# A change to a kernel

A Trainium2 kernel in raw Bass. Each change is traced through the code before it is run; then its result is given, and at the end why.

## The inputs

From the reference program:

~~~python
kernel_name = 'mk_sandwich_d4_jaxref_r8_18dee2'
~~~

The reference program's inputs, by name, type and shape:

~~~text
L0_attn_x: float32 [8, 256, 128]
L0_attn_qkv_w: float32 [128, 384]
L0_attn_qkv_b: float32 [384]
L0_attn_out_w: float32 [128, 128]
L0_attn_out_b: float32 [128]
L0_ffn_sg: float32 [352, 128]
L0_ffn_su: float32 [352, 128]
L0_ffn_sd: float32 [128, 352]
L0_ffn_rg: float32 [7, 352, 128]
L0_ffn_ru: float32 [7, 352, 128]
L0_ffn_rd: float32 [7, 128, 352]
L0_ffn_wr: float32 [7, 128]
L0_ffn_rb: float32 [7]
L1_attn_w_qkv: float32 [128, 384]
L1_attn_w_out: float32 [128, 128]
L1_attn_b_out: float32 [128]
L1_ffn_Wp1: float32 [128, 128]
L1_ffn_bp1: float32 [128]
L1_ffn_Wp2: float32 [128, 8]
L1_ffn_bp2: float32 [8]
L1_ffn_W1: float32 [8, 128, 256]
L1_ffn_b1: float32 [8, 256]
L1_ffn_W2: float32 [8, 256, 128]
L1_ffn_b2: float32 [8, 128]
L1_ffn_Wo: float32 [128, 128]
L1_ffn_bo: float32 [128]
L2_attn_Wq: float32 [128, 1024]
L2_attn_Wk: float32 [128, 256]
L2_attn_Wv: float32 [128, 256]
L2_attn_Wpost: float32 [1024, 128]
L2_ffn_Wp1: float32 [128, 128]
L2_ffn_bp1: float32 [128]
L2_ffn_Wp2: float32 [128, 8]
L2_ffn_bp2: float32 [8]
L2_ffn_W1: float32 [8, 128, 256]
L2_ffn_b1: float32 [8, 256]
L2_ffn_W2: float32 [8, 256, 128]
L2_ffn_b2: float32 [8, 128]
L2_ffn_Wo: float32 [128, 128]
L2_ffn_bo: float32 [128]
L3_attn_Wq: float32 [128, 128]
L3_attn_Wk: float32 [128, 128]
L3_attn_Wv: float32 [128, 128]
L3_attn_Wo: float32 [128, 128]
L3_ffn_centroid: float32 [8, 128]
L3_ffn_Wg: float32 [8, 128, 342]
L3_ffn_bg: float32 [8, 342]
L3_ffn_W1: float32 [8, 128, 342]
L3_ffn_b1: float32 [8, 342]
L3_ffn_W2: float32 [8, 342, 128]
L3_ffn_b2: float32 [8, 128]
~~~

## The kernel

This version passes the check below. Parts that the changes do not touch are left out, as marked.

~~~python
from contextlib import ExitStack
import math
import numpy as np
import concourse.bass as bass
from concourse import mybir
F32 = mybir.dt.float32
F32R = mybir.dt.float32r
U32 = mybir.dt.uint32
I32 = mybir.dt.int32
BF16 = mybir.dt.bfloat16
ALU = mybir.AluOpType
ACT = mybir.ActivationFunctionType
AX = mybir.AxisListType.X
P = 128
# ... lines 15 to 17 left out
TILES = SEQS * T
# ... lines 19 to 27 left out
NE = 8
F_EXP = {0: 352, 3: 342}
FC = 3
RT = 4
RUN = RT * P
RUNS = TILES // RT
DEPTH = 2
class Signal:
    def __init__(self, sem, per):
        self.sem, self.per = sem, per
    def credit(self, eng):
        eng.sem_inc(self.sem, DEPTH * self.per)
# ... lines 40 to 42 left out
def own_wait(eng, sem):
    eng.sem_inc(sem, 1)
# ... lines 45 to 65 left out
def issue(part):
    for _ in part:
        pass
# ... lines 69 to 102 left out
        self.ps = ctx.enter_context(nc.psum_tensor(f"{name}_banks", [P, 8, BANK], F32))
# ... lines 104 to 122 left out
class Norm:
    def __init__(self, st, name, n):
        self.n = n
        self.waited = st.dve_waited
        self.stats = st.sb(f"{name}_stats", [P, n, 6])
# ... lines 128 to 133 left out
    def moments(self, nc, dve, chain, src):
        for j in range(self.n):
            last = nc.vector.bn_stats(self.stats[:, j, :], src(j))
# ... lines 137 to 139 left out
        for j in range(self.n):
            last = nc.vector.bn_aggr(self.mean_var[:, j, :], self.stats[:, j, :])
# ... lines 142 to 152 left out
def add_normed(nc, dve, chain, norm, i, x, tile0, f):
    dve.wait_ge(norm.rstd_ready.sem, norm.rstd_ready.at(i, 1))
    for j in range(norm.n):
        last = norm.apply(nc, j, f[:, j, :], f[:, j, :])
    last.then_inc(chain.next(), 1)
    dve.wait_ge(chain.sem, chain.so_far())
    for j in range(norm.n):
        last = nc.vector.tensor_tensor(x[:, tile0 + j, :], x[:, tile0 + j, :], f[:, j, :], ALU.add)
# ... lines 161 to 169 left out
class Ahead:
    def __init__(self, nc, st, g, n):
        self.nc, self.st, self.g, self.n, self.a = nc, st, g, n, g.ahead
        self.stats_done, self.mv_done, self.var_ready, self.rstd_ready, self.y_done = (st.sem(f"ahead_{k}") for k in (
            "stats_done", "mv_done", "var_ready", "rstd_ready", "y_done"))
    def stats(self, dve, some):
        for t in some:
            self.nc.vector.bn_stats(self.a["stats"][:, t, :], self.g.x[:, t, :]).then_inc(self.stats_done, 1)
    def variance(self, dve):
        dve.wait_ge(self.stats_done, self.n)
        own_wait(dve, self.st.dve_waited)
        for t in range(self.n):
            last = self.nc.vector.bn_aggr(self.a["mv"][:, t, :], self.a["stats"][:, t, :])
# ... lines 183 to 207 left out
class Selected:
    def __init__(self, nc, st, g, key, done, y, yT, hT, rT, f, t, banks, turn_banks=2, nav_banks=2,
# ... lines 210 to 223 left out
        self.stats = {k: st.sb(f"s_{k}_stats", [P, SEQS, T, 6]) for k in ("in", "out")}
# ... lines 225 to 227 left out
        (self.bo_ready, self.in_var, self.in_rstd, self.y_ready, self.yb_ready, self.yT_ps,
# ... lines 229 to 247 left out
    def in_stats(self, dve, i):
        dve.wait_ge(self.done, i + 1)
        for j in range(T):
            last = self.nc.vector.bn_stats(self.stats["in"][:, i, j, :], self.x[:, i * T + j, :])
        last.then_inc(self.in_stats_done, 1)
    def in_variance(self, dve, k):
# ... lines 254 to 256 left out
        for i in of:
            for j in range(T):
                last = self.nc.vector.bn_aggr(self.mv["in"][:, i, j, :], self.stats["in"][:, i, j, :])
# ... lines 260 to 268 left out
    def normed(self, dve, i):
        k = [i in of for of in self.together].index(True)
        dve.wait_ge(self.in_rstd, k + 1)
# ... lines 272 to 292 left out
    def out_stats(self, dve, i):
        dve.wait_ge(self.f_ready, i + 1)
        for j in range(T):
            last = self.nc.vector.bn_stats(self.stats["out"][:, i, j, :], self.f[i % 4][:, j, :])
        last.then_inc(self.out_stats_done, 1)
    def out_moments(self, dve, i):
        dve.wait_ge(self.out_stats_done, i + 1)
        own_wait(dve, self.st.dve_waited)
        for j in range(T):
            last = self.nc.vector.bn_aggr(self.mv["out"][:, i, j, :], self.stats["out"][:, i, j, :])
# ... lines 303 to 314 left out
    def in_power(self, pool, k):
# ... lines 316 to 318 left out
        self.nc.gpsimd.tensor_tensor(self.rstd["in"][:, some, :], self.var["in"][:, some, :],
                                     self.g.minus_half[:, 0:len(of) * T].rearrange("p (i t) -> p i t", t=T),
                                     ALU.pow).then_inc(self.in_rstd, 1)
# ... lines 322 to 361 left out
    def turned(self, pe, i):
        pe.wait_ge(self.y_ready, i + 1)
        before = i + 1 - self.turn_banks if i < SEQS - 1 else i
        if before > 0:
            pe.wait_ge(self.yT_ready, before)
        for j in range(T):
            last = self.nc.tensor.transpose(self.turn_bank(i)[:, j * P:(j + 1) * P], self.y[i][:, j, :], self.g.ident[:, :])
# ... lines 369 to 409 left out
def attention8(nc, g, layer, key, prefetch=None, background=None, spare=None, ffn_key=None, experts_dram=None,
# ... lines 411 to 420 left out
    with ExitStack() as ctx:
        st = Stage(nc, ctx, f"a{layer}")
        ps = st.ps
# ... lines 424 to 428 left out
        y = [g.ahead["y"][:, k * T:(k + 1) * T, :] for k in range(2)]
# ... lines 430 to 445 left out
        stats = {k: st.sb(f"{k}_stats", [P, SEQS, T, 6]) for k in ("in", "out")}
# ... lines 447 to 451 left out
        (in_var, in_rstd, y_ready, yT_ps, yT_ready, qk_ps, cos_ready, rot_ps, rot_ready, qk_ready, hi_ready, lo_ready, v_ps,
         v_ready, stack_ps, stack_ready) = (st.sem(n) for n in (
             "in_var", "in_rstd", "y_ready", "yT_ps", "yT_ready", "qk_ps", "cos_ready", "rot_ps", "rot_ready", "qk_ready",
# ... lines 455 to 460 left out
        ahead = Ahead(nc, st, g, RT if causal else T)
# ... lines 462 to 521 left out
        def _(pool):
# ... lines 523 to 545 left out
            def step(s, u):
# ... lines 547 to 555 left out
                if u == DI + 2 and i0 == 0 and rope:
                    pool.sem_inc(in_rstd, 1)
                elif u == (1 if causal else DI + 2) and i0 in valid:
                    pool.wait_ge(in_var, i0 + 1)
                    nc.gpsimd.tensor_tensor(rstd["in"][:, i0, :], var["in"][:, i0, :], g.minus_half[:, 0:T],
                                            ALU.pow).then_inc(in_rstd, 1)
# ... lines 562 to 596 left out
            for s in range(SLOTS):
                for u in range(S):
# ... lines 599 to 601 left out
                    if causal and s == LASTS + 4 and u == MP:
                        ahead.power(pool)
            pool.wait_ge(x_done, SEQS)
            if ffn_key:
# ... lines 606 to 608 left out
                for i in range(1, SEQS):
                    ffn.out_power(pool, i)
                    ffn.residual(pool, i - 1)
                    if i == 5:
                        ahead.power(pool)
# ... lines 614 to 618 left out
        def _(dve):
            def operands():
# ... lines 621 to 623 left out
                if causal:
                    dve.wait_ge(g.loaded["first"], 32)
                    nc.vector.tensor_copy(masks[:, :, :], g.masks[:, 0:1, :])
                    nc.vector.tensor_copy(ident16[:, :], g.ident[:, :]).then_inc(masks_ready, 1)
            def row_stats(k, i, src):
                for j in range(T):
                    last = nc.vector.bn_stats(stats[k][:, i, j, :], src(j))
                last.then_inc(stats_ready[k], 1)
            def variance(k, i, done):
                dve.wait_ge(stats_ready[k], i + 1)
                own_wait(dve, st.dve_waited)
                for j in range(T):
                    last = nc.vector.bn_aggr(mv[k][:, i, j, :], stats[k][:, i, j, :])
# ... lines 637 to 662 left out
            def step(s, u):
# ... lines 664 to 711 left out
                if u == DY and i0 in valid and (causal or i0):
                    dve.wait_ge(in_rstd, i0 + 1)
# ... lines 714 to 782 left out
            if rope:
                dve.sem_inc(y_ready, 1)
                dve.sem_inc(stats_ready["in"], 1)
                dve.sem_inc(in_var, 1)
                operands()
            for s in range(SLOTS):
                for u in range(S):
# ... lines 790 to 792 left out
                    if causal and s == LASTS + 4 and u == MP:
                        dve.wait_ge(x_done, RT // T)
                        ahead.stats(dve, range(RT))
                        ahead.variance(dve)
            if causal:
                dve.wait_ge(ahead.var_ready, 1)
            if ffn_key:
# ... lines 800 to 806 left out
                for i in range(2, SEQS):
# ... lines 808 to 811 left out
                    if i == 5:
                        ahead.stats(dve, range(T))
                    if i == 6:
                        ahead.variance(dve)
                ffn.out_moments(dve, LASTS)
                ffn.added(dve, LASTS - 1)
                ahead.normed(dve)
                ffn.added(dve, LASTS)
                dve.wait_ge(ahead.y_done, 1)
# ... lines 821 to 955 left out
        def _(pe):
# ... lines 957 to 959 left out
            def busy(n, bank):
                for _ in range(n):
                    mm(ps[:, bank, 0:P], g.ident[:, :], g.ident[:, :], start=True, stop=True)
# ... lines 963 to 1069 left out
            def row_maxima(i, h):
                pe.wait_ge(rowmax_ready, S * i + (h + 1) * HS)
                j = 2 * pair(i, h)
                for t in range(T):
                    last = nc.tensor.transpose(ps[0:2 * NG, h, t * P:(t + 1) * P], rowmax[i % 2][:, t, HG * j:HG * j + 2 * HG],
                                               g.ident[:, :])
                last.then_inc(max_ps, 1)
            def step(s, u):
                ip, i1, i2, i3 = s - 1, s - 2, s - 3, s - 4
                scores(i1, i2, u)
                if u == 0 and ip in valid:
# ... lines 1081 to 1083 left out
                    for t in range(T):
                        last = nc.tensor.transpose(ps[:, 0, t * P:(t + 1) * P], y[ip % 2][:, t, :], g.ident[:, :])
# ... lines 1086 to 1145 left out
                if u == MO and i3 in valid:
# ... lines 1147 to 1149 left out
                    for t in range(T):
                        last = nc.tensor.transpose(ps[:, 7, t * P:(t + 1) * P], cx[:, t, :], g.ident[:, :])
# ... lines 1152 to 1250 left out
    if n < NE:
        w |= {"last_gu_hi": sb("last_gu_hi", [P, width]), "last_gu_lo": sb("last_gu_lo", [P, width]),
              "last_down": sb("last_down", [P, FC, 2, P]), "raw_gu": sb("raw_gu", [P, width], F32),
              "raw_down": sb("raw_down", [P, FC, P], F32)}
    else:
        w["last_row"] = sb("last_row", [P, n, width], F32)
    w["offset"], w["bytes"], w["gu_hi_bytes"] = offset, nc.sbuf_base - offset, 4 * n * width
    w["loaded"] = ctx.enter_context(nc.semaphore(f"e{layer}_loaded"))
    w["parts"] = (16 if n < NE else 32) + 16 * FC
    return w
def weight_parts(w, layer, e):
    if e is None or (type(e) is int and e == ROUTED[layer]):
        return w["last_gu_hi"][:, :], w["last_gu_lo"][:, :], w["last_down"][:, :, :, :]
    return w["gu_hi"][:, e, :], w["gu_lo"][:, e, :], w["down"][:, e, :, :, :]
def raw_parts(w, layer, e):
    r = ROWS_DOWN[layer] - 2 * P
    if e == ROUTED[layer]:
        return w["raw_gu"][:, :], w["raw_down"][:, 0:2, :], w["raw_down"][0:r, 2, :]
    return (w["gu_lo"][:, e, :].bitcast(F32), w["down"][:, e, 0:2, 1, :].bitcast(F32),
            w["down"][0:r, e, 2, 1, :].bitcast(F32))
MOE = {
    0: [("router", NE), ("logit_bias", NE), ("iota", NE)],
    3: [("router", NE), ("iota", NE)],
}
MIX = [("wqk", 2 * P), ("wv", P), ("wo", P), ("blocks", P)]
ROUTED = {0: NE - 1, 3: NE}
TOKENS = TILES * P
FIRST_SHARED = 10
ROW = P + 2
def blocks_of(layer):
    return (2 * TOKENS + ROUTED[layer] * (P - 1)) // P
def early_blocks(layer):
    return -((ROUTED[layer] * (P - 1) - TOKENS) // P)
def dispatch_rows(layer):
    return ROUTED[layer] * TOKENS + P
def fill_rows(eng, g, layer, part, parts, done):
    n = dispatch_rows(layer) // P
    a, b = n * part // parts, n * (part + 1) // parts
# ... lines 1289 to 1295 stand in the diff
              "slot", ("score", 2), ("norm", 3), "slot", ("gap", 2), ("one_hot", 2), "slot", ("spot", 2), ("share", 2),
              ("send", 2), ("router", 3), "slot", ("score", 3), "slot", ("gap", 3), ("one_hot", 3), "slot",
              ("spot", 3), ("share", 3), ("send", 3), "slot", ("map", 0)]
    slots = iter(range(-2, W + 2))
    return [("slot", next(slots)) if e == "slot" else e for e in events] + [("slot", s) for s in slots]
def mixed_events(W):
    less = {("c_stats", 0): [0], ("c_stats", 1): [1], ("c_norm", 1): [2], ("c_scores", 0): [3], ("c_stats", 2): [4],
            ("stats", 0): [5], ("norm", 1): [6], ("stats", 2): [7]}
    highs = {("c_norm", 0): [0, 1], ("c_zn", 0): [2, 3], ("norm", 0): [4, 5], ("norm", 1): [6], ("norm", 2): [7]}
    splits = {("c_norm", 1): [0, 1], ("c_shift", 0): [2, 3], ("c_shift", 1): [4], ("c_shift", 2): [5], ("norm", 2): [6],
              ("c_shift", 3): [7]}
    def with_weights(e):
        return ([e] + [("high", s) for s in highs.get(e, [])] + [("split", s) for s in splits.get(e, [])]
                + [("less_last", s) for s in less.get(e, [])])
    events = with_weights(("c_stats", 0)) + with_weights(("c_norm", 0))
    for k in range(RUNS + 3):
        a, b, c, d = k, k - 1, k - 2, k - 3
        step = [("c_shift", c), ("c_res", c), ("c_scores", b), ("c_proj", a), ("stats", c), ("send", d - 1, 3),
                ("one_hot", d), ("c_zn", b), ("gap", d), ("ranked", d), ("norm", c), ("routed", d), ("early", d),
                ("send", d, 0), ("c_stats", a + 1), ("c_out", b), ("send", d, 1), ("router", c), ("c_norm", a + 1),
                ("score", c), ("send", d, 2)]
        ranked = [("spot", d), ("share", d)]
        for e in step:
            if 0 <= e[1] < RUNS and e[0] in ("ranked", "routed"):
                events += ranked if (e[0] == "ranked") == (d == RUNS // 2) else []
            elif 0 <= e[1] < RUNS and (e[0] != "early" or d == RUNS // 2):
                events += with_weights(e)
    events += [("send", RUNS - 1, 3)]
    events.remove(("gap", RUNS - 1))
    at = events.index(("spot", RUNS - 1)) + 1
    events = events[:at] + [("slot", -2), ("slot", -1), ("gap", RUNS - 1)] + events[at:]
    return events + [("map", 0)] + [("slot", s) for s in range(W + 2)]
def experts(nc, g, layer, key, w, mix=None, out=None):
    width = F_EXP[layer]
    by_distance = layer == 3
    SCALE = float(D8) ** -0.5
    rows_of = [P, P, width - 2 * P]
    down_rows_of = [P, P, ROWS_DOWN[layer] - 2 * P]
# ... lines 1334 to 1340 left out
    with ExitStack() as ctx:
        st = Stage(nc, ctx, f"m{layer}")
        ps = st.ps
# ... lines 1344 to 1351 left out
        score = [st.sb(f"score{k}", [P, RT, NE]) for k in range(2)]
# ... lines 1353 to 1365 left out
        before = st.sb("before", [P, NE, NE])
# ... lines 1367 to 1385 left out
        stats = {k: st.sb(f"{k}_stats", [P, TILES, 6]) for k in kinds}
# ... lines 1387 to 1389 left out
        if by_distance:
# ... lines 1391 to 1399 left out
            cy, cyT = flat[3][:, 0:RUN], flat[3][:, RUN:2 * RUN]
# ... lines 1401 to 1405 left out
        (tables_ready, places_ready, region_ready, hi_ready, split_ready, in_var, in_rstd, y_ready, copied, yT_ps,
         yT_ready, router_ps, score_ready, top_ready, gap_ready, th_ready, share_ready, one_hot_ready, rank_ps, spot_ready,
         idx_ready, early_map, late_map) = (st.sem(n) for n in (
             "tables_ready", "places_ready", "region_ready", "hi_ready", "split_ready", "in_var",
             "in_rstd", "y_ready", "copied", "yT_ps", "yT_ready", "router_ps", "score_ready", "top_ready", "gap_ready",
# ... lines 1411 to 1419 left out
        ahead = Ahead(nc, st, g, T)
# ... lines 1421 to 1424 left out
        if by_distance:
            dist_ready, c2_ready, c2_ps, less_ready, stored = (st.sem(n) for n in (
                "dist_ready", "c2_ready", "c2_ps", "less_ready", "stored"))
            (c_in_var, c_in_rstd, c_y_ready, c_yT_ps, c_yT_ready, c_qk_ps, c_qk_ready, c_v_ps, c_v_ready, c_z_ps,
             c_top_ready, c_exp_ready, c_zn_ready, c_cx_ps, c_cx_ready, c_out_ps, c_out_var, c_out_rstd, c_shift_ready,
             c_f_ready, c_x_done) = (st.sem(n) for n in (
                 "c_in_var", "c_in_rstd", "c_y_ready", "c_yT_ps", "c_yT_ready", "c_qk_ps", "c_qk_ready", "c_v_ps",
# ... lines 1432 to 1442 left out
        W = len(work)
        first_early, first_late = work.index(("routed", 0)), work.index(("routed", EARLY))
        events = mixed_events(W) if by_distance else shared_first_events(W)
        events += [("combine", 0), ("combine", 1), ("shift", 0), ("combine", 2), ("shift", 1), ("combine", 3),
                   ("shift", 2), ("residual", 0), ("residual", 1), ("ahead", 0), ("shift", 3), ("ahead_power", 0),
# ... lines 1448 to 1495 left out
        def _(pool):
# ... lines 1497 to 1526 left out
                                             result[b % RB][:, :], None, bounds_check=2 * TOKENS - 1,
                                             oob_is_err=False).then_inc(result_sent[b % RB], 16)
                if b == NB - 1:
                    pool.drain()
            for kind, r, *t in events:
                if kind == "c_stats" and r == 0:
                    pool.sem_inc(c_in_rstd, 1)
                elif kind == "c_stats":
                    power("c_in", r, c_in_var, c_in_rstd)
                if kind == "c_out":
                    power("c_out", r, c_out_var, c_out_rstd)
                if kind == "stats" and r == 0 and not by_distance:
                    pool.sem_inc(in_rstd, 1)
                elif kind == "stats":
                    power("in", r, in_var, in_rstd)
                if kind == "ahead_power" and not by_distance:
                    ahead.power(pool)
                if kind == "score" and by_distance:
                    pool.wait_ge(top_ready, r + 1)
                    if r >= 2:
                        pool.wait_ge(gap_ready, r - 1)
                    nc.gpsimd.tensor_tensor(dist[r % 2][:, :, :], top[r % 2][:, :, 0:2],
                                            g.plus_half[:, 0:2 * RT].rearrange("p (t c) -> p t c", t=RT),
                                            ALU.pow).then_inc(dist_ready, 1)
                if kind == "send":
                    send(r, t if t else range(RT))
                if kind == "slot" and routed(r - 2) is not None:
                    send_result(r - 2)
                if kind == "combine":
                    if not by_distance:
                        pool.wait_ge(parts_loaded[r], 32)
                        a = parts[r]
                        nc.gpsimd.tensor_tensor(a[:, 0, :, :], a[:, 0, :, :], a[:, 1, :, :], ALU.add).then_inc(sum_ready, 1)
                if kind == "shift":
                    power("out", r, out_var, out_rstd)
            pool.wait_ge(x_done, RUNS + 1)
        @block.vector
        def _(dve):
# ... lines 1565 to 1570 stand in the diff
                dve.wait_ge(c2_ps, 1)
                nc.vector.tensor_copy(c2[:, NE:2 * NE], c2_sum).then_inc(c2_ready, 1)
                dve.wait_ge(c2_ready, 3)
            else:
                nc.vector.memset(ps[:, 5, 2 * P:3 * P], 0.0).then_inc(hidden_ones, 1)
            def tables():
                dve.wait_ge(tables_ready, 1)
                nc.vector.tensor_copy(limit_f[:, :], limit[:, :])
                nc.vector.tensor_copy(number_f[:, :], number[:, :])
                io = at["iota"]
                nc.vector.tensor_tensor(before[:, :, :], io.rearrange("p (e o) -> p e o", o=1).to_broadcast([P, NE, NE]),
                                        io.rearrange("p (o e) -> p o e", o=1).to_broadcast([P, NE, NE]), ALU.is_ge)
                for k in range(2):
                    last = nc.vector.tensor_copy(yrow[k][:, :, P:P + 1].rearrange("p t o -> p (t o)").bitcast(I32),
                                                 place[:, k, :])
                last.then_inc(places_ready, 1)
                if by_distance:
                    nc.vector.memset(yrow[1][:, :, P - 1:P], 1.0)
            def moments(k, r, src, done):
                for j in range(RT):
                    last = nc.vector.bn_stats(stats[k][:, r * RT + j, :], src(j))
                steps.after(last)
                steps.wait(dve)
                own_wait(dve, st.dve_waited)
                for j in range(RT):
                    last = nc.vector.bn_aggr(mv[k][:, r * RT + j, :], stats[k][:, r * RT + j, :])
                steps.after(last)
                steps.wait(dve)
                nc.vector.tensor_scalar(var[k][:, tiles(r)], mv[k][:, tiles(r), 1], EPS, None, ALU.add).then_inc(done, 1)
            def centred(k, j, r, o):
                t = r * RT + j
                m, s = (g.ahead["mv"], g.ahead["rstd"]) if r == 0 and not by_distance else (mv[k], rstd[k])
                return nc.vector.tensor_scalar(o, x[:, t, :], m[:, t, 0:1], s[:, t:t + 1], ALU.subtract, ALU.mult)
            def less_last(e):
                dve.wait_ge(w["loaded"], w["parts"])
                raw_gu, _, _ = raw_parts(w, layer, e)
                nc.vector.tensor_tensor(raw_gu, raw_gu, w["last_row"][:, e, :], ALU.subtract).then_inc(less_ready, 1)
            def split(e):
                r = down_rows_of[2]
                dve.wait_ge(hi_ready, e + 1)
                gu_hi, gu_lo, down = weights(e)
                raw_gu, raw_full, raw_rest = raw_parts(w, layer, e)
                nc.vector.tensor_tensor(gu_lo, raw_gu, gu_hi.bitcast(F32), ALU.subtract)
                nc.vector.tensor_tensor(down[:, 0:2, 1, :], raw_full, down[:, 0:2, 0, :].bitcast(F32), ALU.subtract)
                nc.vector.tensor_tensor(down[0:r, 2, 1, :], raw_rest, down[0:r, 2, 0, :].bitcast(F32),
                                        ALU.subtract).then_inc(split_ready, 1)
            def channel_norm(r):
                dve.wait_ge(c_in_rstd, r + 1)
                if r >= 1:
                    dve.wait_ge(c_yT_ps, r)
                for j in range(RT):
                    last = centred("c_in", j, r, cy[:, j * P:(j + 1) * P])
                last.then_inc(c_y_ready, 1)
            def channel_scores(r):
                dve.wait_ge(c_z_ps, r + 1)
                steps.after(nc.vector.tensor_tensor(
                    cz[:, :, :], ps[:, 4, 0:2 * P].rearrange("p (s q) -> p s q", s=2),
                    cat["blocks"].rearrange("p (o q) -> p o q", o=1).to_broadcast([P, 2, P]), ALU.add))
                steps.wait(dve)
                steps.after(nc.vector.reduce_max(ctop[:, :], cz[:, :, :], AX))
                steps.wait(dve)
                nc.vector.tensor_scalar(cneg[:, :], ctop[:, :], -SCALE, None, ALU.mult).then_inc(c_top_ready, 1)
            def channel_weights(r):
                dve.wait_ge(c_exp_ready, r + 1)
                steps.after(nc.vector.reciprocal(crecip[:, :], ctotal[:, :]))
                steps.wait(dve)
                if r >= 1:
                    dve.wait_ge(c_cx_ps, r)
                for s in range(2):
                    last = nc.vector.tensor_scalar(czn[:, s, :], cz_exp[:, s, :], crecip[:, s:s + 1], None, ALU.mult)
                last.then_inc(c_zn_ready, 1)
            def shifts(k, r, o, ready, done):
                dve.wait_ge(ready, r + 1)
# ... lines 1644 to 1650 stand in the diff
            def scores(r):
                k = r % 2
                if r >= 2:
                    dve.wait_ge(dist_ready if by_distance else gap_ready, r - 1)
                if by_distance:
                    steps.after(nc.vector.tensor_tensor(sq_y[:, tiles(r)], mv["in"][:, tiles(r), 1], rstd["in"][:, tiles(r)],
                                                        ALU.mult))
                    steps.wait(dve)
                    steps.after(nc.vector.tensor_tensor(sq_y[:, tiles(r)], sq_y[:, tiles(r)], rstd["in"][:, tiles(r)],
                                                        ALU.mult))
                dve.wait_ge(router_ps, r + 1)
                if by_distance:
                    nc.vector.memset(yrow[0][:, tiles(r), P - 1:P], 1.0)
                logit_bias = c2[:, NE:2 * NE] if by_distance else at["logit_bias"]
                bc = logit_bias.rearrange("p (o e) -> p o e", o=1).to_broadcast([P, RT, NE])
                nc.vector.tensor_tensor(score[k][:, :, :], logits.rearrange("p (t e) -> p t e", t=RT),
                                        bc, ALU.add).then_inc(logits_read, 1)
                dve.wait_ge(logits_read, r + 1)
                if by_distance:
                    steps.after(nc.vector.scalar_tensor_tensor(
                        score[k][:, :, :], sq_y[:, tiles(r)].rearrange("p (t o) -> p t o", o=1).to_broadcast([P, RT, NE]),
                        float(P), score[k][:, :, :], ALU.mult, ALU.add))
                    steps.wait(dve)
                    steps.after(nc.vector.tensor_scalar(score[k][:, :, :], score[k][:, :, :], 1e-12, None, ALU.max))
                    steps.wait(dve)
                own_wait(dve, st.dve_waited)
                for t in range(RT):
                    last = nc.vector.max(top[k][:, t, :], score[k][:, t, :])
                last.then_inc(score_ready, 1)
                dve.wait_ge(score_ready, r + 1)
                own_wait(dve, st.dve_waited)
                for t in range(RT):
                    last = nc.vector.max_index(top_at[k][:, t, :], top[k][:, t, :], score[k][:, t, :])
                last.then_inc(top_ready, 1)
                dve.wait_ge(top_ready, r + 1)
                steps.after(nc.vector.tensor_copy(top_atf[k][:, :, :], top_at[k][:, :, 0:2]))
            def gaps(r):
# ... lines 1688 to 1805 left out
                dve.wait_ge(second_ready, i + 1)
                if by_distance:
                    if b >= RB:
                        dve.wait_ge(result_sent[b % RB], 16 * (b // RB))
                    nc.vector.scalar_tensor_tensor(result[b % RB][:, :], o[:, 0:P], yb[b % YB][:, P + 1:P + 2],
                                                   second[i % 2][:, :], ALU.mult, ALU.add).then_inc(result_ready, 1)
                else:
                    nc.vector.tensor_tensor(result[b % RB][:, :], o[:, 0:P], result[b % RB][:, :], ALU.add).then_inc(
                        result_ready, 1)
            def combine(r):
                a = parts[r]
                if by_distance:
                    dve.wait_ge(parts_loaded[r], 32)
                    nc.vector.tensor_tensor(a[:, 0, :, :], a[:, 0, :, :], a[:, 1, :, :], ALU.add).then_inc(f_ready, 1)
                else:
                    dve.wait_ge(sum_ready, r + 1)
                    if r == 0:
                        dve.wait_ge(result_ready, W)
                    nc.vector.tensor_tensor(a[:, 0, :, :], a[:, 0, :, :], shared[:, tiles(r), :], ALU.add).then_inc(f_ready, 1)
                dve.wait_ge(f_ready, r + 1)
                moments("out", r, lambda j: a[:, 0, j, :], out_var)
            def centred_last():
                a = parts[RUNS - 1]
                for j in range(RT // 2, RT):
                    t = (RUNS - 1) * RT + j
                    last = nc.vector.tensor_scalar(a[:, 1, j, :], a[:, 0, j, :], mv["out"][:, t, 0:1], rstd["out"][:, t:t + 1],
                                                   ALU.subtract, ALU.mult)
                last.then_inc(half_normed, 1)
            def added(r, ready, n, j0, j1):
                dve.wait_ge(ready, n)
                some = slice(r * RT + j0, r * RT + j1)
                nc.vector.tensor_tensor(x[:, some, :], x[:, some, :], parts[r][:, 1, j0:j1, :], ALU.add).then_inc(x_done, 1)
            def residual(r):
                if r < RUNS - 1:
                    added(r, fn_ready, r + 1, 0, RT)
                else:
                    added(r, half_normed, 1, RT // 2, RT)
# ... lines 1843 to 1853 stand in the diff
                    dve.wait_ge(x_done, 1)
                    ahead.stats(dve, range(T))
                    ahead.variance(dve)
                if kind == "ahead_normed" and not by_distance:
                    ahead.normed(dve)
                if kind == "c_scores":
                    channel_scores(r)
                if kind == "c_zn":
                    channel_weights(r)
                if kind == "c_out":
                    dve.wait_ge(c_out_ps, r + 1)
                    if r == RUNS - 1:
                        nc.vector.memset(ps[:, 5, 2 * P:3 * P], 1.0).then_inc(hidden_ones, 1)
                    moments("c_out", r, lambda j: ps[:, 6, j * P:(j + 1) * P], c_out_var)
                if kind == "c_shift":
                    shifts("c_out", r, cshift, c_out_rstd, c_shift_ready)
                if kind == "c_res":
                    dve.wait_ge(c_f_ready, r + 1)
                    nc.vector.tensor_tensor(x[:, tiles(r), :], x[:, tiles(r), :],
                                            cf[:, :].rearrange("p (t d) -> p t d", t=RT), ALU.add).then_inc(c_x_done, 1)
                    dve.wait_ge(c_x_done, r + 1)
                if kind == "stats" and r == 0 and not by_distance:
                    dve.sem_inc(in_var, 1)
                elif kind == "stats":
                    moments("in", r, lambda j: x[:, r * RT + j, :], in_var)
                if kind == "norm":
                    norm(r)
                if kind == "score":
                    scores(r)
                if kind == "one_hot":
                    choices(r)
                if kind == "gap":
                    gaps(r)
                if kind == "spot":
                    spots(r)
                if kind == "share":
                    share(r)
# ... lines 1891 to 1898 left out
                if kind == "slot":
# ... lines 1900 to 1915 left out
                if (kind, r) == ("c_norm", 0) or (not by_distance and n == 7):
                    tables()
            dve.wait_ge(x_done, RUNS + 1)
            if not by_distance:
                dve.wait_ge(ahead.y_done, 1)
        @block.scalar
        def _(act):
# ... lines 1923 to 1968 left out
            for kind, r, *_ in events:
                if kind == "c_norm":
                    act.wait_ge(c_yT_ps, r + 1)
                    if r >= 1:
                        act.wait_ge(c_v_ps, r)
                    nc.scalar.activation(cyT[:, :], ps[:, 0, :], ACT.Copy).then_inc(c_yT_ready, 1)
# ... lines 1975 to 2000 left out
                if kind == "norm":
                    act.wait_ge(yT_ps, r + 1)
                    if r >= 2:
                        act.wait_ge(router_ps, r - 1)
                    nc.scalar.activation(yT[r % 2][:, :], ps[:, 7, :], ACT.Copy).then_inc(yT_ready, 1)
                    act.wait_ge(y_ready, r + 1)
                    n = P - 1 if by_distance else P
                    nc.scalar.activation(yrow[1][:, tiles(r), 0:n], yrow[0][:, tiles(r), 0:n], ACT.Copy).then_inc(copied, 1)
                if kind == "gap":
                    act.wait_ge(gap_ready, r + 1)
                    if r >= 2:
                        act.wait_ge(share_ready, r - 1)
                    if by_distance:
                        nc.scalar.activation(th[r % 2][:, :], gap[r % 2][:, :], ACT.Exp).then_inc(th_ready, 1)
                    else:
                        nc.scalar.activation(th[r % 2][:, :], gap[r % 2][:, :], ACT.Tanh, scale=0.5).then_inc(th_ready, 1)
                if kind == "high":
                    high(r)
                if kind == "gap" and r == RUNS - 1 and by_distance:
                    nc.scalar.preload_act_table(ACT.Silu)
                if kind == "slot":
                    if there(r):
                        gates(r)
                    if there(r + 2):
                        high_y(r + 2)
                    if there(r - 1):
                        high_hT(r - 1)
                    if there(r - 2):
                        results(r - 2)
                if kind == "combine" and r == 0:
                    load_parts(act, 1)
                    if not by_distance:
                        nc.scalar.preload_act_table(ACT.Exp)
                if kind == "shift":
                    normed(r, shift_ready, fn_ready, lambda j: parts[r][:, 1, j, :], lambda j: parts[r][:, 0, j, :], "out", shift,
                           RT // 2 if r == RUNS - 1 else RT)
        @block.tensor
        def _(pe):
            mm = nc.tensor.matmul
# ... lines 2040 to 2045 stand in the diff
            if not by_distance:
                for _ in range(4):
                    mm(ps[:, 7, 0:P], g.ident[:, :], g.ident[:, :], start=True, stop=True)
            pe.wait_ge(tables_ready, 2)
            router = c2[:, 2 * NE:3 * NE] if by_distance else at["router"]
            def keep_busy(n, b):
                for _ in range(n):
                    mm(ps[:, b, 0:P], g.ident[:, :], g.ident[:, :], start=True, stop=True)
            def channel_projections(r):
                pe.wait_ge(c_yT_ready, r + 1)
                if r >= 1:
                    pe.wait_ge(c_qk_ready, r)
                for j in range(RT):
                    last = mm(ps[:, 2 + j // 2, (j % 2) * 2 * P:(j % 2 + 1) * 2 * P], cyT[:, j * P:(j + 1) * P], cat["wqk"],
                              start=True, stop=True)
                last.then_inc(c_qk_ps, 1)
                if r >= 1:
                    pe.wait_ge(c_v_ready, r)
                mm(ps[:, 1, :], cat["wv"], cyT[:, :], start=True, stop=True).then_inc(c_v_ps, 1)
            def channel_scores(r):
                if r == RUNS - 1:
                    keep_busy(11, 0)
                pe.wait_ge(c_qk_ready, r + 1)
                if r >= 1:
                    pe.wait_ge(c_top_ready, r)
                if r >= 2:
                    pe.wait_ge(score_ready, r - 1)
                qk = cqk[r % 2]
                for s in range(2):
                    for t in range(T):
                        j = s * T + t
                        last = mm(ps[:, 4, s * P:(s + 1) * P], qk[:, j, P:2 * P], qk[:, j, 0:P], start=t == 0, stop=t == T - 1)
                last.then_inc(c_z_ps, 1)
            def channel_values(r):
                if r == RUNS - 1:
                    keep_busy(24, 0)
                if r >= 1:
                    pe.wait_ge(c_cx_ready, r)
                keep_busy((0, 4, 4, 0)[r], 5)
# ... lines 2085 to 2096 left out
            def ranks(r):
                if by_distance and r >= RUNS - 2:
                    keep_busy((24, 16)[r - RUNS + 2], 0)
                if by_distance and r + 2 < RUNS:
                    pe.wait_ge(c_top_ready, r + 3)
                if not by_distance and r + 1 < RUNS:
                    pe.wait_ge(yT_ready, r + 2)
                    pe.wait_ge(logits_read, r + 1)
                    if r == 0:
                        keep_busy(6, 7)
# ... lines 2107 to 2120 left out
            def turn(i):
# ... lines 2122 to 2130 left out
                nc.tensor.transpose(ps[:, 4, 0:P], src, g.ident[:, :]).then_inc(t_ps, 1)
# ... lines 2132 to 2136 left out
                    o = ps[:, 2 * (i % 2) + k, 0:width]
                    s = slice(k * width, (k + 1) * width)
                    mm(o, y_hi[i % 3][:, :], gu_hi[:, s], start=True, stop=False)
                    mm(o, y_hi[i % 3][:, :], gu_lo[:, s], start=False, stop=False)
                    last = mm(o, y_lo[i % 3][:, :], gu_hi[:, s], start=False, stop=True)
                last.then_inc(gu_ps, 1)
            def turn_h(i):
                pe.wait_ge(h_ready, i + 1)
                if i >= 1:
                    pe.wait_ge(hT_lo_ready, i)
                else:
                    pe.wait_ge(hidden_ones, 1)
                for c in range(FC):
                    r = rows_of[c]
                    last = nc.tensor.transpose(ps[0:r, 5, c * P:(c + 1) * P], h[i % 2][:, c * P:c * P + r], g.ident[:, :])
                last.then_inc(hT_ps, 1)
            def down(i, e):
                if i == W - 1:
                    pe.wait_ge(hT_lo_ready, i + 1)
                behind = 2 if i >= by_turns else 1
                if i >= behind:
                    pe.wait_ge(result_ready, i - behind + 1)
                o = ps[:, out_bank(i), 0:2 * P]
                both = o.rearrange("p (k d) -> p k d", k=2)
                _, _, part = weights(e)
                for c in range(FC):
                    r = down_rows_of[c]
                    mm(both, hT_hi[i % 2][0:r, c, :], part[0:r, c, :, :], start=c == 0, stop=False)
                    last = mm(o[:, 0:P], hT_lo[i % 2][0:r, c, :], part[0:r, c, 0, :], start=False,
                              stop=c == FC - 1)
                last.then_inc(down_ps, 1)
            expert = {}
            def expert_of(i):
                if routed(i) is None:
                    return None
                if i not in expert:
                    expert[i] = pe.value_load(map_entry(work[i][1], 0), min_val=0, max_val=E - 1)
# ... lines 2174 to 2187 stand in the diff
                if kind == "c_scores":
                    channel_scores(r)
                if kind == "c_zn":
                    channel_values(r)
                if kind == "c_out":
                    channel_output(r)
                if kind == "norm":
                    if not by_distance:
                        keep_busy((0, 3, 7, 3)[r], next_gate)
                    if r >= 1:
                        pe.wait_ge(yT_ready, r)
                    if not by_distance:
                        if r >= 1:
                            pe.wait_ge(logits_read, r)
                            keep_busy((7, 8, 10)[r - 1], 7)
                    else:
                        keep_busy((0, 0, 7, 12)[r], 7)
                    pe.wait_ge(y_ready, r + 1)
                    for j in range(RT):
                        last = nc.tensor.transpose(ps[:, 7, j * P:(j + 1) * P], yrow[0][:, r * RT + j, 0:P], g.ident[:, :])
                    last.then_inc(yT_ps, 1)
                if kind == "router":
                    if not by_distance:
                        keep_busy((2, 0, 3, 3)[r], next_gate)
                    pe.wait_ge(yT_ready, r + 1)
                    if by_distance and r + 1 < RUNS:
                        pe.wait_ge(c_top_ready, r + 2)
                    if r >= 1:
                        pe.wait_ge(rank_read, r)
                    for j in range(RT):
                        last = mm(logits[:, j * NE:(j + 1) * NE], yT[r % 2][:, j * P:(j + 1) * P], router, start=True,
                                  stop=True)
                    last.then_inc(router_ps, 1)
                if kind == "spot":
                    ranks(r)
                if kind == "slot":
                    if r == -2 and by_distance:
                        keep_busy(4, 0)
# ... lines 2226 to 2246 left out
            if not by_distance:
                pe.wait_ge(out_rstd, RUNS - 1)
                for _ in range(14):
                    mm(ps[:, 0, 0:P], g.ident[:, :], g.ident[:, :], start=True, stop=True)
GQA = [("wq", NH * D64), ("wk", NG * P), ("wv", NG * D64), ("wpost", NH * D64)]
def grouped_attention_ffn(nc, g, key, head_rows_dram, w, last_loads, ffn_key, experts_dram):
# ... lines 2253 to 2257 left out
    with ExitStack() as ctx:
        st = Stage(nc, ctx, "a2")
        ps = st.ps
        at = columns(g.w[key], GQA)
        y = [st.sb(f"y{k}", [P, T, P]) if k else g.ahead["y"][:, 0:T, :] for k in range(6)]
        ahead = Ahead(nc, st, g, RT)
# ... lines 2264 to 2289 left out
        stats = {k: st.sb(f"{k}_stats", [P, SEQS, T, 6]) for k in ("in", "out")}
# ... lines 2291 to 2294 left out
        (in_var, in_rstd, y_ready, yT_ps, yT_ready, q_ps, q_hi, q_lo, k_ps, k_hi, k_lo, v_ps, v_ready) = (
            st.sem(n) for n in ("in_var", "in_rstd", "y_ready", "yT_ps", "yT_ready", "q_ps", "q_hi", "q_lo", "k_ps", "k_hi",
# ... lines 2297 to 2374 left out
        def _(pool):
            def in_power(i):
                pool.wait_ge(in_var, i + 1)
                nc.gpsimd.tensor_tensor(rstd["in"][:, i, :], var["in"][:, i, :], g.minus_half[:, 0:T],
                                        ALU.pow).then_inc(in_rstd, 1)
# ... lines 2380 to 2389 left out
            def prologue():
                pool.sem_inc(in_rstd, 1)
# ... lines 2392 to 2449 left out
            for i in range(1, SEQS):
                ffn.out_power(pool, i)
                ffn.residual(pool, i - 1)
                if i == 5:
                    ahead.power(pool)
# ... lines 2455 to 2457 left out
        def _(dve):
            def moments(k, i, src, done):
                for j in range(T):
                    last = nc.vector.bn_stats(stats[k][:, i, j, :], src(j))
# ... lines 2462 to 2464 left out
                for j in range(T):
                    last = nc.vector.bn_aggr(mv[k][:, i, j, :], stats[k][:, i, j, :])
# ... lines 2467 to 2555 left out
            def in_normed(i):
                dve.wait_ge(in_rstd, i + 1)
# ... lines 2558 to 2563 left out
            def prologue():
                dve.sem_inc(y_ready, 1)
                dve.sem_inc(in_var, 1)
# ... lines 2567 to 2643 left out
            for i in range(2, SEQS):
# ... lines 2645 to 2648 left out
                if i in (4, 5):
                    dve.wait_ge(ffn.x_done, i - 3)
                    ahead.stats(dve, range((i - 4) * T, (i - 3) * T))
                if i == 6:
                    ahead.variance(dve)
            ffn.out_moments(dve, LAST)
            ffn.added(dve, LAST - 1)
            ahead.normed(dve)
            ffn.added(dve, LAST)
            dve.wait_ge(ahead.y_done, 1)
# ... lines 2659 to 2795 left out
        def _(pe):
            mm = nc.tensor.matmul
            pe.wait_ge(loaded, 16)
            def busy(n, bank):
                for _ in range(n):
                    mm(ps[:, bank, 0:P], g.ident[:, :], g.ident[:, :], start=True, stop=True)
# ... lines 2802 to 2876 left out
            def row_maxima(i, j):
                pe.wait_ge(rowmax_ready, S * i + 2 * j + 2)
                for t in range(T):
                    last = nc.tensor.transpose(ps[0:HG, 0, t * P:(t + 1) * P],
                                               rowmax[i % 2][:, t, j, :, :].rearrange("p h n -> p (h n)"), g.ident[:, :])
# ... lines 2882 to 2894 left out
            def turn(i):
                for t in range(T):
                    last = nc.tensor.transpose(ps[:, 0, SEQ + t * P:SEQ + (t + 1) * P], y[i % 6][:, t, :], g.ident[:, :])
# ... lines 2898 to 3092 left out
class Globals:
    pass
def program(nc, a, out_dram):
    g = Globals()
    with ExitStack() as ctx:
# ... lines 3098 to 3100 left out
        g.ident = sb("ident", [P, P])
# ... lines 3102 to 3104 left out
        g.ahead = {k: sb(f"ahead_{k}", [P, RT] + shape) for k, shape in (
            ("stats", [6]), ("mv", [2]), ("var", []), ("rstd", []), ("y", [P]))}
# ... lines 3107 to 3145 left out
        def load_rest(sp):
            sp.dma_start(g.ident[:, :], a["ident"]).then_inc(g.loaded["first"], 16)
# ... lines 3148 to 3174 left out
def packed(inputs):
# ... lines 3176 to 3178 left out
    a = {"x": f32("L0_attn_x"), "ident": np.eye(P, dtype=np.float32)}
# ... lines 3180 to 3256 left out
~~~

## The check

Each version is built for the chip and then run in the instruction-level simulator with its race detector on. The run must end, and the outputs must be finite and agree with the reference within bounds. A version can fail by a data race, a semaphore race, a deadlock, NaN or inf, wrong values, a read of memory that it has not written, or a refusal by the build. The simulator fills memory that was never written with NaN and refuses most reads of bytes that still belong to an earlier tile.

## Change 1, to the kernel above

~~~diff
--- before.py
+++ after.py
@@ -1289,7 +1289,7 @@
     eng.dma_start(g.rows[layer][a:b, :, :].rearrange("n p c -> p n c"),
                   g.fill[:, :].rearrange("p (o c) -> p o c", o=1).to_broadcast([P, b - a, ROW])).then_inc(done, 16)
 def shared_first_events(W):
-    events = [("stats", 0), ("stats", 1), ("norm", 0), ("stats", 2), ("router", 0), "slot", ("score", 0), ("norm", 1),
+    events = [("stats", 0), ("norm", 0), ("stats", 1), ("stats", 2), ("router", 0), "slot", ("score", 0), ("norm", 1),
               "slot", ("gap", 0), ("one_hot", 0), ("spot", 0), ("share", 0), ("send", 0, 0), ("send", 0, 1),
               ("send", 0, 2), "slot", ("router", 1), ("stats", 3), ("send", 0, 3), ("score", 1), ("norm", 2), "slot",
               ("gap", 1), ("one_hot", 1), "slot", ("spot", 1), ("share", 1), ("send", 1), ("router", 2), ("early", 0),
@@ -1565,6 +1565,8 @@
             dve.wait_ge(loaded, 16)
             nc.vector.tensor_scalar(region[:, :], at["iota"], float(TOKENS), None, ALU.mult).then_inc(region_ready, 1)
             if by_distance:
+                dve.sem_inc(c_in_var, 1)
+                dve.sem_inc(c_y_ready, 1)
                 nc.vector.memset(ones_f[:, :], 1.0)
                 nc.vector.tensor_tensor(c2[:, 0:NE], at["router"], at["router"], ALU.mult).then_inc(c2_ready, 1)
                 nc.vector.tensor_scalar(c2[:, 2 * NE:3 * NE], at["router"], -2.0, None, ALU.mult).then_inc(c2_ready, 1)
@@ -1644,7 +1646,8 @@
                 nc.vector.scalar_tensor_tensor(o[:, tiles(r)], mv[k][:, tiles(r), 0], -1.0, rstd[k][:, tiles(r)],
                                                ALU.mult, ALU.mult).then_inc(done, 1)
             def norm(r):
-                dve.wait_ge(in_rstd, r + 1)
+                if r or by_distance:
+                    dve.wait_ge(in_rstd, r + 1)
                 for j in range(RT):
                     last = centred("in", j, r, yrow[0][:, r * RT + j, 0:P])
                 last.then_inc(y_ready, 1)
@@ -1843,11 +1846,11 @@
                     added(r, fn_ready, r + 1, 0, RT // 2)
             for n, (kind, r, *_) in enumerate(events):
                 if kind == "c_stats" and r == 0:
-                    dve.sem_inc(c_in_var, 1)
+                    pass
                 elif kind == "c_stats":
                     moments("c_in", r, lambda j: x[:, r * RT + j, :], c_in_var)
                 if kind == "c_norm" and r == 0:
-                    dve.sem_inc(c_y_ready, 1)
+                    pass
                 elif kind == "c_norm":
                     channel_norm(r)
                 if kind == "ahead" and not by_distance:
@@ -2040,6 +2043,9 @@
             pe.wait_ge(loaded, 16)
             if by_distance:
                 pe.wait_ge(g.loaded[mix], 16)
+                for j in range(RT):
+                    last = nc.tensor.transpose(ps[:, 0, j * P:(j + 1) * P], g.ahead["y"][:, j, :], g.ident[:, :])
+                last.then_inc(c_yT_ps, 1)
                 pe.wait_ge(c2_ready, 2)
                 mm(c2_sum, ones_f[:, :], c2[:, 0:NE], start=True, stop=True).then_inc(c2_ps, 1)
                 pe.wait_ge(c2_ready, 3)
@@ -2174,14 +2180,12 @@
                 return expert[i]
             next_gate = 0
             for kind, r, *_ in events:
-                if kind == "c_norm":
-                    if r >= 1:
-                        pe.wait_ge(c_yT_ready, r)
-                    keep_busy((2, 0, 8, 6)[r], 0)
+                if kind == "c_norm" and r >= 1:
+                    pe.wait_ge(c_yT_ready, r)
+                    keep_busy((0, 0, 8, 6)[r], 0)
                     pe.wait_ge(c_y_ready, r + 1)
                     for j in range(RT):
-                        last = nc.tensor.transpose(ps[:, 0, j * P:(j + 1) * P],
-                                                   cy[:, j * P:(j + 1) * P] if r else g.ahead["y"][:, j, :], g.ident[:, :])
+                        last = nc.tensor.transpose(ps[:, 0, j * P:(j + 1) * P], cy[:, j * P:(j + 1) * P], g.ident[:, :])
                     last.then_inc(c_yT_ps, 1)
                 if kind == "c_proj":
                     channel_projections(r)
~~~

### Trace

1. The hunks, in order.
 - `shared_first_events`: `("norm", 0)` moves ahead of `("stats", 1)` (layer 0 only).
 - DVE setup, layer 3: `sem_inc` of `c_in_var` and `c_y_ready` moves here, before `ones_f` and `c2` are written.
 - `norm(r)`: the `in_rstd >= 1` wait goes for r = 0 in layer 0.
 - DVE event loop: the two increments become `pass`.
 - PE setup, layer 3: four transposes of `g.ahead["y"]` into PSUM bank 0, then `c_yT_ps` +1, before the `c2_sum` matmul.
 - PE `c_norm`: r = 0 disappears, with two `keep_busy` matmuls on bank 0; r >= 1 reads only `cy`.

2. Event positions. The old layer-0 list begins stats0, stats1, norm0, stats2, router0, slot, score0, norm1. The new one begins stats0, norm0, stats1, stats2, router0, slot, score0, norm1. `n == 7` is norm1 in both, so `tables()` keeps its place. The bare `"slot"` entries are numbered by order among themselves, which has not changed. The length is also equal, so later positions hold.

3. Does norm(0) in layer 0 need `in_rstd >= 1`? Pool's increment for stats 0 is `pool.sem_inc(in_rstd, 1)`, with no computation attached. `centred` takes `g.ahead["mv"]` and `g.ahead["rstd"]` when `r == 0 and not by_distance`. These come from the preceding attention stage, where DVE runs `ahead.variance(dve)`, Pool runs `ahead.power(pool)`, and DVE in layer 0 ends with `dve.wait_ge(ahead.var_ready, 1)`. The removed wait never signalled a producer of these bytes. It did hold DVE behind Pool's setup. But norm(0) touches nothing that this setup writes, and `tables()` has its own `tables_ready` wait, so nothing here relied on the removed one.

4. Counts of `in_rstd` in layer 0: sem_inc gives 1, the power for r = 1 gives 2, r = 2 gives 3, r = 3 gives 4. norm(1) waits for 2, norm(2) for 3 and norm(3) for 4. Pool is the only source and its power waits follow `in_var`: DVE's bare increment gives 1, moments(1) gives 2. Could the power for r = 1 be met early? No: level 2 needs DVE's `tensor_scalar` completion as well. Dropping the wait at 1 changes no threshold.

5. norm(0) now precedes moments(1) on DVE. It reads `x` tiles 0 to 3 and writes `yrow[0]` tiles 0 to 3, columns 0 to P-1. moments(1) reads `x` tiles 4 to 7 and writes stats, mv and var rows 4 to 7. These are disjoint. `tables()` writes column P of yrow, also disjoint. PE waits `y_ready >= 1` before its transposes, and ACT waits the same before copying to `yrow[1]`. Neither needs stats 1. Could a cycle form? PE's norm0 waits only on y_ready and its own setup, and Pool's stats1 waits on DVE, which has no new wait. No cycle arises.

6. Layer 3, `c_in_var`: the early increment gives 1. Run 1's moments gives 2, run 2 gives 3, run 3 gives 4. Pool's first event `("c_stats", 0)` only does `pool.sem_inc(c_in_rstd, 1)`; `power("c_in", 1, ...)` needs two increments. An early 1 cannot satisfy it. No r = 0 wait on `c_in_var` is printed.

7. Layer 3, `c_y_ready`: the early increment gives 1, channel_norm(1) gives 2, run 3 gives 4. PE now first waits for `r + 1 = 2` at r = 1. The level cannot be reached without the `cy` writes, and the last wait is 4. No wait at 1 remains on PE.

8. Source of the early transposes. `g.ahead["y"]` has RT = 4 tiles, and `range(RT)` reads all four. The grouped-attention stage uses `Ahead(nc, st, g, RT)` and finishes with `dve.wait_ge(ahead.y_done, 1)`. Formerly PE met `c_y_ready >= 1`, a bare DVE increment made inside this stage. Does losing it lose the order to the writer? DVE performs the y_done wait before leaving its previous block; the join between blocks is what carries it to PE. The block's closing lines are left out, but every stage's setup already relies on such a join: layer 0's PE writes bank 7 after only `loaded`, and reads `g.ident` there. The identity load was already consumed by earlier stages.

9. Bank 0 ownership. The group is four [128,128] FP32 outputs, columns 0 to 511, exactly 2048 bytes, one bank. ACT waits `c_yT_ps >= 1`, then copies `ps[:, 0, :]` to `cyT`. Which PE write follows? `c2_sum`, then nothing on bank 0 until `c_norm` r = 1, which first has `pe.wait_ge(c_yT_ready, r)`, i.e. 1. The old `keep_busy(2, 0)` at r = 0 would now have raced with ACT's read, and it has gone. The r = 1 entry is 0; the r = 2 and r = 3 entries, 8 and 6, come after waits 2 and 3. Other `keep_busy(..., 0)` calls are at r >= RUNS - 2 and unchanged.

10. Is `c2_sum` itself in bank 0? Its definition is left out. If so, its matmul would collide with ACT's copy or overwrite y's transpose. The printed banks of the mix are 0 for yT, 1 for v, 2 and 3 for qk, 4 for z, 5 for channel values, 6 for output, 7 for yT. Nothing printed places the sum in bank 0. This stays open, without evidence for a fault. Likewise, whether `ones_f` shares bytes with `cyT` in `flat[3]` is not shown; it would matter because ACT may now write `cyT` before the c2 matmul reads `ones_f`.

11. `c_yT_ps` counts: setup gives 1, then r = 1, 2, 3 give 2, 3, 4. ACT waits r + 1 and channel_norm(1) waits 1. The old transposes at r = 0 are removed, so there is no double count. `cy` for run 1 is not read by the early transposes, so DVE may write it after level 1. PE's `c_proj` for r = 0 still waits `c_yT_ready >= 1`.

12. Deadlock in layer 3 setup: PE transposes wait for nothing new; then PE waits `c2_ready >= 2`, DVE provides two increments and waits `c2_ps`, PE posts it, DVE posts the third. ACT's wait is satisfied earlier, never later. The chain closes.

13. Weighing: the removed waits were tied to bare increments, and all thresholds still match. The riskiest new access is ACT's read of bank 0 beside PE's following work; `pe.wait_ge(c_yT_ready, r)` at r = 1 closes the printed part, with the location of `c2_sum` unseen. The forecast is a pass.

Verdict before the run: it passes the check (chance of passing: 80 in 100).

### Result

The version passed the check.

## Why change 1 passed

A near version deadlocked:

~~~text
DeadlockException: Deadlock detected!
simulate(): machine quiescent with 14 timeline(s) still parked — deadlock:
  Core 0: PL is stuck at I-17261 (EventSemaphore, just before kernel.py:1519): m3_places_ready (Sem122) is 0 and must be >= 1. Nothing found on this core adds to it under that name.
  Core 0: SP is stuck at I-16627 (EventSemaphore, just before kernel.py:1483): m3_rows_sent0 (Sem170) is 0 and must be >= 256. PL I-17264 (DMACopy, kernel.py:1519) would add 16, but comes 2 instructions after I-17261,
~~~

From that version to this one:

~~~diff
--- before.py
+++ after.py
@@ -1847,9 +1847,9 @@
             for n, (kind, r, *_) in enumerate(events):
                 if kind == "c_stats" and r == 0:
-                    continue
+                    pass
                 elif kind == "c_stats":
                     moments("c_in", r, lambda j: x[:, r * RT + j, :], c_in_var)
                 if kind == "c_norm" and r == 0:
-                    continue
+                    pass
                 elif kind == "c_norm":
                     channel_norm(r)
~~~

The easiest place to break is the tail of the DVE event loop. After the kind branches stands `if (kind, r) == ("c_norm", 0) or (not by_distance and n == 7):`, which calls `tables()`. In layer 3 only the ("c_norm", 0) event meets that condition, and `tables()` issues `last.then_inc(places_ready, 1)`.

The change empties that event's branch by moving its increment to the setup. It leaves `pass`, so control still falls through to the call. The near version had `continue` there. `tables()` was then never traced in layer 3, no instruction added to `places_ready`, and the message says just that: `m3_places_ready` is 0, must be >= 1, and nothing adds to it. PL stops at I-17261. SP waits for `m3_rows_sent0` >= 256, which needs PL's DMA I-17264, two instructions after the stuck one. The `continue` on ("c_stats", 0) skips no printed ("c_stats", 0) work, though part of the loop is left out.

The rule comes from the code: Python's `continue` drops every later test of that trip. The moved increments still give the first count of each semaphore, and PE's r = 0 transposes are issued once, in the setup. In the old order the removed `in_rstd` wait at r = 0 met only a bare Pool increment.

On a chip. No chip run of this version is shown, and a pass in the simulator leaves that open.

The trace in hindsight. The forecast was right, but the trace never tested the line that decides the near version. Step 2 checks only `n == 7` for `tables()`, and step 12 closes the layer 3 setup without asking who raises `places_ready`. The pass rests otherwise on steps 3 to 9 and 11, whose counts hold.

Step 9 is false in "Other `keep_busy(..., 0)` calls are at r >= RUNS - 2": the slot branch also issues `keep_busy(4, 0)` at r == -2 in layer 3. That call is unchanged.

Step 8 rested on left-out block endings. Step 10 left open the bank of `c2_sum` and the bytes of `ones_f`; the pass shows no fault there in the simulator.

To carry over. When a loop branch is emptied because its work has moved, check what stands after the branch in the same trip: a later test on the same event may issue a semaphore's only increment, and `pass` keeps it where `continue` drops it.
